# A change to a kernel

A Trainium2 kernel in Tile for eight cores. Each change is traced through the code before it is run; then its result is given, and at the end why.

## The inputs

From the reference program:

~~~python
kernel_name = 'mk_recurrent_d2_jaxref_r8_0e0e1d'
~~~

The reference program's inputs, by name, type and shape, before any split over the cores:

~~~text
L0_attn_x: bfloat16 [4, 1024, 128]
L0_attn_Wk: bfloat16 [128, 128]
L0_attn_Wq: bfloat16 [128, 128]
L0_attn_Wv: bfloat16 [128, 128]
L0_attn_Wa: bfloat16 [128, 128]
L0_attn_Wb: bfloat16 [128, 128]
L0_ffn_w1_w: bfloat16 [512, 128]
L0_ffn_w1_s: bfloat16 [512]
L0_ffn_w2_w: bfloat16 [512, 128]
L0_ffn_w2_s: bfloat16 [512]
L0_ffn_h1_w: bfloat16 [512, 512]
L0_ffn_h1_s: bfloat16 [512]
L0_ffn_h2_w: bfloat16 [512, 512]
L0_ffn_h2_s: bfloat16 [512]
L0_ffn_w3_w: bfloat16 [128, 512]
L0_ffn_w3_s: bfloat16 [128]
L1_attn_Wq: bfloat16 [128, 512]
L1_attn_bq: bfloat16 [512]
L1_attn_Wk: bfloat16 [128, 512]
L1_attn_bk: bfloat16 [512]
L1_attn_Wv: bfloat16 [128, 512]
L1_attn_bv: bfloat16 [512]
L1_attn_Wo: bfloat16 [512, 128]
L1_attn_bo: bfloat16 [128]
L1_attn_alpha: bfloat16 [8, 64]
L1_attn_aug_param: bfloat16 [1, 8, 64]
L1_attn_ln_scale: bfloat16 [128]
L1_attn_ln_bias: bfloat16 [128]
L1_ffn_W_qkv: bfloat16 [128, 384]
L1_ffn_b_qkv: bfloat16 [384]
L1_ffn_W_gate: bfloat16 [128, 8]
L1_ffn_b_gate: bfloat16 [8]
L1_ffn_W_experts: bfloat16 [8, 128, 128]
L1_ffn_b_experts: bfloat16 [8, 128]
~~~

## The kernel

This version passes the check below.

~~~python
from contextlib import ExitStack
import concourse.tile as tile
import concourse.bass as bass
from concourse import mybir
from concourse.libnrt import PhysicalAddress, get_dma_mask_from_physical, logical_to_physical_core_id
from concourse.kernels.custom_comms.operand import DstId, remote_transfer
AF = mybir.ActivationFunctionType
ALU = mybir.AluOpType
AX = mybir.AxisListType
ENG = mybir.EngineType
F32 = mybir.dt.float32
BF = mybir.dt.bfloat16
I32 = mybir.dt.int32
U32 = mybir.dt.uint32
UNSAFE = 4096.0 * 8.0
def input_shard_spec():
    return {"L0_attn_x": (("core_a", "core_b"), "hbm", None)}
def kernel(tc, ins, outs):
    nc = tc.nc
    V, S, G, T = nc.vector, nc.scalar, nc.gpsimd, nc.tensor
    out = outs[0].rearrange("b s d -> (b s) d").rearrange("(r p) d -> p r d", p=128)
    x = ins["L0_attn_x"]
    def bc(ap, shape):
        return ap.to_broadcast(shape)
    with tc.sbuf_pool(name="cst", bufs=1) as cp, tc.sbuf_pool(name="wrk", bufs=2) as wp, \
            ExitStack() as l0x, tc.psum_pool(name="ps", bufs=3) as ps, \
            tc.psum_pool(name="pm", bufs=2) as pmp:
        def sb(name, shape, dt=BF):
            return cp.tile(shape, dt, name=name)
        l0p = l0x.enter_context(tc.sbuf_pool(name="l0", bufs=1))
        def sb0(name, shape, dt=BF):
            return l0p.tile(shape, dt, name=name)
        def psS():
            return ps.tile([128, 2, 512], F32, name="psS", tag="S")
        def psm(shape=(128, 512), dt=F32):
            return pmp.tile(list(shape), dt, name="psm", tag="m")
        xin = sb("xin", [128, 4, 128])
        nc.sync.dma_start(out=xin[:], in_=x[0].rearrange("(t p) d -> p t d", t=4))
        wz = sb("wz", [128, 512])
        V.memset(wz[:], 0.0)
        eps0 = sb("eps0", [128, 1], F32)
        V.memset(eps0[:], 1e-5)
        junk = sb("junk", [128, 4], F32)
        def load(eng, name, shape, src, dt=BF, mk=sb):
            t = mk("w_" + name, shape, dt)
            eng.dma_start(out=t[:], in_=src)
            return t
        r4 = "(p c) i -> p c i"
        w1n = load(S, "w1", [128, 4, 128], ins["L0_ffn_w1_w"].rearrange(r4, c=4), mk=sb0)
        w2n = load(S, "w2", [128, 4, 128], ins["L0_ffn_w2_w"].rearrange(r4, c=4), mk=sb0)
        S.activation(junk[:, 0:1], eps0[:], AF.Sqrt)
        wq0 = load(nc.sync, "wq0", [128, 128], ins["L0_attn_Wq"][:, :], mk=sb0)
        wa0 = load(nc.sync, "wa0", [128, 128], ins["L0_attn_Wa"][:, :], mk=sb0)
        wk0 = load(nc.sync, "wk0", [128, 128], ins["L0_attn_Wk"][:, :], mk=sb0)
        h1n = load(nc.sync, "h1", [128, 4, 512], ins["L0_ffn_h1_w"].rearrange(r4, c=4), mk=sb0)
        scb = sb("scb", [128, 5, 4])
        for k, nm in enumerate(["w1_s", "w2_s"]):
            nc.sync.dma_start(out=scb[:, k, :], in_=ins["L0_ffn_" + nm].rearrange("(p c) -> p c", c=4))
        wb0 = load(nc.sync, "wb0", [128, 128], ins["L0_attn_Wb"][:, :], mk=sb0)
        wv0 = load(nc.sync, "wv0", [128, 128], ins["L0_attn_Wv"][:, :], mk=sb0)
        for k, nm in ((2, "h1_s"), (3, "h2_s")):
            nc.sync.dma_start(out=scb[:, k, :], in_=ins["L0_ffn_" + nm].rearrange("(p c) -> p c", c=4))
        h2n = load(nc.sync, "h2", [128, 4, 512], ins["L0_ffn_h2_w"].rearrange(r4, c=4), mk=sb0)
        w3n = load(nc.sync, "w3", [128, 512], ins["L0_ffn_w3_w"][:, :], mk=sb0)
        nc.sync.dma_start(out=scb[:, 4, 0:1], in_=ins["L0_ffn_w3_s"].rearrange("(p c) -> p c", c=1))
        wqkv = load(nc.sync, "wqkv", [128, 384], ins["L1_ffn_W_qkv"][:, :])
        rows = sb("rows", [1, 1024])
        R_BQKV, R_BG, R_LS, R_LB, R_BO = 0, 384, 512, 640, 768
        for off, src in [(R_BQKV, ins["L1_ffn_b_qkv"]), (R_BG, ins["L1_ffn_b_gate"]), (R_LS, ins["L1_attn_ln_scale"]),
                         (R_LB, ins["L1_attn_ln_bias"]), (R_BO, ins["L1_attn_bo"])]:
            n = src.shape[0]
            nc.sync.dma_start(out=rows[0:1, off:off + n], in_=src[None, :])
        pcb = sb("pcb", [128, 5, 4])
        for k, src in enumerate([ins["L1_attn_bq"], ins["L1_attn_bk"], ins["L1_attn_bv"]]):
            nc.sync.dma_start(out=pcb[:, k, :], in_=src.rearrange("(p c) -> p c", c=4))
        nc.sync.dma_start(out=pcb[:, 3, :], in_=ins["L1_attn_alpha"].rearrange("h d -> (h d)").rearrange("(p c) -> p c", c=4))
        nc.sync.dma_start(out=pcb[:, 4, :], in_=ins["L1_attn_aug_param"].rearrange("o h d -> (o h d)").rearrange("(p c) -> p c", c=4))
        wq1 = load(nc.sync, "wq1", [128, 512], ins["L1_attn_Wq"][:, :])
        wk1 = load(nc.sync, "wk1", [128, 512], ins["L1_attn_Wk"][:, :])
        wv1 = load(nc.sync, "wv1", [128, 512], ins["L1_attn_Wv"][:, :])
        wg = load(nc.sync, "wg", [128, 8], ins["L1_ffn_W_gate"][:, :])
        we = load(nc.sync, "we", [128, 8, 128], ins["L1_ffn_W_experts"].rearrange("e d f -> d e f"))
        wo = load(nc.sync, "wo", [128, 4, 128], ins["L1_attn_Wo"].rearrange(r4, c=4))
        bexp = load(nc.sync, "bexp", [8, 128], ins["L1_ffn_b_experts"][:, :])
        ident = sb("ident", [128, 128])
        G.memset(ident[:], 1.0)
        G.affine_select(out=ident[:], in_=ident[:], compare_op=ALU.is_equal, fill=0.0, base=0, pattern=[[-1, 128]], channel_multiplier=1)
        ones = sb("ones", [128, 128])
        G.memset(ones[:], 1.0)
        u = sb0("u", [128, 8, 129])
        G.memset(u[:, :, 128:129], 1.0)
        mhalf = sb("mhalf", [128, 4], F32)
        G.memset(mhalf[:], -0.5)
        zer4 = sb("zer4", [128, 4], F32)
        G.memset(zer4[:], 0.0)
        wpad = sb("wpad", [128, 2, 16, 32])
        G.memset(wpad[:].bitcast(F32), 0.0)
        brow = sb("brow", [1, 2, 16, 32])
        G.memset(brow[:].bitcast(F32), 0.0)
        vpad = sb("vpad", [128, 8, 16, 32])
        G.memset(vpad[:].bitcast(F32), 0.0)
        G.memset(vpad[:, :, :, 8:9], 1.0)
        ind = sb("ind", [128, 8])
        G.memset(ind[:], 0.125)
        G.affine_select(out=ind[:], in_=ind[:], compare_op=ALU.is_ge, fill=0.0, base=0, pattern=[[-16, 8]], channel_multiplier=1)
        G.affine_select(out=ind[:], in_=ind[:], compare_op=ALU.is_ge, fill=0.0, base=15, pattern=[[16, 8]], channel_multiplier=-1)
        indT = sb("indT", [8, 128])
        G.memset(indT[:], 1.0)
        G.affine_select(out=indT[:], in_=indT[:], compare_op=ALU.is_ge, fill=0.0, base=0, pattern=[[1, 128]], channel_multiplier=-16)
        G.affine_select(out=indT[:], in_=indT[:], compare_op=ALU.is_ge, fill=0.0, base=15, pattern=[[-1, 128]], channel_multiplier=16)
        sel = sb("sel", [8, 8, 128])
        G.memset(sel[:], 1.0)
        G.affine_select(out=sel[:], in_=sel[:], compare_op=ALU.is_equal, fill=0.0, base=0, pattern=[[-1, 8], [0, 128]], channel_multiplier=1)
        iota = sb("iota", [128, 4, 8], F32)
        G.iota(iota[:], pattern=[[0, 4], [1, 8]], base=0, channel_multiplier=0, allow_small_or_imprecise_dtypes=True)
        peerN = sb("peerN", [128, 512])
        peerT = sb("peerT", [128, 512])
        sin = sb("sin", [128, 4], F32)
        gath = sb("gath", [128, 4, 8, 4, 32])
        def evac(eng, dst, src):
            if eng is V:
                V.tensor_copy(dst, src)
            else:
                S.copy(dst, src)
        def transp(dst, blocks, eng):
            pt = psm((128, len(blocks), 128), BF)
            for k, b in enumerate(blocks):
                T.transpose(pt[:, k, :], b, ident[:])
            evac(eng, dst, pt[:])
        with tc.collective(replica_groups=[list(range(8))], shared_outs=[peerN[:], peerT[:], sin[:], gath[:]], sems=7) as cc:
            sem_n, sem_x, sem_s = cc.sems[0:3]
            sem_g = cc.sems[3:7]
            def arms(engines=(ENG.Pool,), n=128):
                for arm in tc.SwitchCoreId(list(engines), n=n):
                    r = arm.logical % 8
                    base = arm.logical % 128 - r
                    odd = arm.node_id_4 & 1 if n == 512 else 0
                    def to(k, arm=arm, base=base, odd=odd):
                        ph = logical_to_physical_core_id(base + k, odd, trn_type="TRN2")
                        pa = PhysicalAddress.from_phys(ph)
                        return [DstId(rid=arm.pa.rid, pnc=pa.pnc)], get_dma_mask_from_physical(arm.pa.phys % 128, ph)
                    yield r, to
            def swap(src, dst, sem):
                for r, to in arms():
                    d, m = to(r ^ 1)
                    cc.remote_dma_fused([remote_transfer(dst_ids=d, dma_engine_mask=m, remote_sem=sem.sem, src=src(r), dst=dst[:])])
                cc.wait_inc(sem, 16, acquire=[dst[:]])
            warm = psS()
            for k in range(8):
                T.matmul(warm[:, k % 2, :], wz[:, 0:128], wz[:], start=True, stop=True)
            def ln_stats(src, st, mv):
                for t in range(4):
                    V.bn_stats(st[:, t, :], src(t))
                    V.bn_aggr(mv[:, t, :], st[:, t, :])
            def ln_apply(src, dst, mv, rs, nmr):
                S.activation(rs[:], mv[:, :, 1], AF.Sqrt, bias=eps0[:])
                V.reciprocal(rs[:], rs[:])
                V.scalar_tensor_tensor(nmr[:], mv[:, :, 0], -1.0, rs[:], ALU.mult, ALU.mult)
                for t in range(4):
                    if t < 2:
                        V.tensor_scalar(dst(t), src(t), mv[:, t, 0:1], rs[:, t:t + 1], ALU.subtract, ALU.mult)
                    else:
                        S.activation(dst(t), src(t), AF.Identity, bias=nmr[:, t:t + 1], scale=rs[:, t:t + 1])
            def small(n):
                return sb("st" + n, [128, 4, 6], F32), sb("mv" + n, [128, 4, 2], F32), sb("rs" + n, [128, 4], F32), sb("nmr" + n, [128, 4], F32)
            xn0 = sb0("xn0", [128, 4, 128])
            xnT = sb("xnT", [128, 512])
            st, mv, rs, nmr = small("0")
            ln_stats(lambda t: xin[:, t, :], st, mv)
            ln_apply(lambda t: xin[:, t, :], lambda t: xn0[:, t, :], mv, rs, nmr)
            S.activation(junk[:, 1:2], rs[:, 0:1], AF.Tanh)
            w12T = sb0("w12T", [128, 8, 128])
            transp(w12T[:, 0:4, :], [w1n[:, c, :] for c in range(4)], V)
            transp(w12T[:, 4:8, :], [w2n[:, c, :] for c in range(4)], V)
            transp(xnT[:].rearrange("d (t p) -> d t p", t=4), [xn0[:, t, :] for t in range(4)], V)
            swap(lambda r: xnT[:], peerN, sem_n)
            pm = psm()
            T.matmul(pm[:, 0:128], wa0[:], wq0[:], start=True, stop=True)
            bT = sb0("bT", [128, 128])
            S.copy(bT[:], pm[:, 0:128])
            pm = psm()
            T.matmul(pm[:, 0:128], bT[:], wk0[:], start=True, stop=True)
            amat = sb0("amat", [128, 128])
            S.copy(amat[:], pm[:, 0:128])
            scf = sb("scf", [128, 6, 4], F32)
            V.tensor_copy(scf[:, 0:2, :], scb[:, 0:2, :])
            V.tensor_scalar(scf[:, 0, :], scf[:, 0, :], 0.5, None, ALU.mult)
            V.tensor_tensor(scf[:, 1, :], scf[:, 0, :], scf[:, 1, :], ALU.mult)
            h0 = sb0("h0", [128, 4, 512])
            def ffn1(c):
                pa = psS()
                T.matmul(pa[:, 0, :], w12T[:, c, :], xnT[:], start=True, stop=True)
                T.matmul(pa[:, 1, :], w12T[:, 4 + c, :], xnT[:], start=True, stop=True)
                sa = wp.tile([128, 512], F32, name="sa", tag="sa")
                S.activation(sa[:], pa[:, 0, :], AF.Tanh, scale=scf[:, 0, c:c + 1])
                V.scalar_tensor_tensor(sa[:], sa[:], 1.0, pa[:, 0, :], ALU.add, ALU.mult)
                V.scalar_tensor_tensor(h0[:, c, :], pa[:, 1, :], scf[:, 1, c:c + 1], sa[:], ALU.mult, ALU.mult)
            ffn1(0)
            pm = psm()
            T.matmul(pm[:], amat[:], xnT[:], start=True, stop=True)
            tT = sb0("tT", [128, 512])
            S.copy(tT[:], pm[:])
            ffn1(1)
            def big_T(wn, name, engs):
                wT = sb0(name, [128, 4, 512])
                for c in range(4):
                    transp(wT[:, c, :].rearrange("p (o f) -> p o f", o=4), [wn[:, o, c::4] for o in range(4)], engs[c])
                return wT
            halvesN = (xnT, peerN)
            prs = []
            def scores(t):
                e = psS()
                for j in range(2):
                    T.matmul(e[:, j, :], tT[:, t * 128:(t + 1) * 128], halvesN[j][:], start=True, stop=True)
                ef = e[:].rearrange("p a b -> p (a b)")
                nm = wp.tile([128, 1], F32, name="nm", tag="nm")
                V.tensor_reduce(nm[:], ef, AX.X, ALU.max, negate=True)
                pr = sb0(f"pr{t}", [128, 1024])
                S.activation(pr[:], ef, AF.Exp, bias=nm[:])
                prs.append(pr)
            ffn1(2)
            ffn1(3)
            h1T = big_T(h1n, "h1T", (S, S, S, S))
            for t in range(4):
                scores(t)
            wbT = sb("wbT", [128, 128])
            transp(wbT[:][:, None, :], [wb0[:]], S)
            pm = psm()
            T.matmul(pm[:, 0:128], wv0[:], wbT[:], start=True, stop=True)
            wvb = sb("wvb", [128, 128])
            S.copy(wvb[:], pm[:, 0:128])
            for hh in range(2):
                pm = psm((128, 4, 128))
                for t in range(4):
                    T.matmul(pm[:, t, :], halvesN[hh][:, t * 128:(t + 1) * 128], wvb[:], start=True, stop=True)
                evac(S if hh == 0 else V, u[:, hh * 4:hh * 4 + 4, 0:128], pm[:])
            V.tensor_copy(scf[:, 2:4, :], scb[:, 2:4, :])
            V.tensor_copy(scf[:, 4, 0:1], scb[:, 4, 0:1])
            h2T = big_T(h2n, "h2T", (V, V, V, V))
            w3s = sb0("w3s", [128, 512])
            G.tensor_scalar(w3s[:], w3n[:], scf[:, 4, 0:1], None, ALU.mult)
            w3T = sb0("w3T", [128, 4, 128])
            transp(w3T[:], [w3s[:, c::4] for c in range(4)], V)
            def hidden(src, wT, k, name):
                h = sb0(name, [128, 4, 512])
                for c2 in range(2):
                    pa = psS()
                    for j in range(2):
                        co = 2 * c2 + j
                        for c in range(4):
                            T.matmul(pa[:, j, :], wT[:, c, co * 128:(co + 1) * 128], src[:, c, :], start=(c == 0), stop=(c == 3))
                    for j in range(2):
                        co = 2 * c2 + j
                        S.activation(h[:, co, :], pa[:, j, :], AF.Gelu, scale=scf[:, k, co:co + 1])
                return h
            hA = hidden(h0, h1T, 2, "hA")
            sraw = sb0("sraw", [128, 4, 128], F32)
            def attn_out(t):
                prT = wp.tile([128, 8, 128], BF, name="prT", tag="prT")
                transp(prT[:], [prs[t][:, k * 128:(k + 1) * 128] for k in range(8)], V)
                so = psm((128, 129))
                for k in range(8):
                    T.matmul(so[:], prT[:, k, :], u[:, k, :], start=(k == 0), stop=(k == 7))
                ri = wp.tile([128, 1], F32, name="ri", tag="ri")
                V.reciprocal(ri[:], so[:, 128:129])
                V.tensor_scalar(sraw[:, t, :], so[:, 0:128], ri[:], 0.5, ALU.mult, ALU.mult)
            for t in range(4):
                attn_out(t)
            hB = hidden(hA, h2T, 3, "hB")
            gp = psm((128, 4, 128))
            for t in range(4):
                for c in range(4):
                    T.matmul(gp[:, t, :], hB[:, c, t * 128:(t + 1) * 128], w3T[:, c, :], start=(c == 0), stop=(c == 3))
            gth = sb0("gth", [128, 4, 128], F32)
            S.activation(gth[:], gp[:], AF.Tanh, scale=0.5)
            S.activation(junk[:, 2:3], gth[:, 0, 0:1], AF.Square)
            sg = sb0("sg", [128, 4, 128], F32)
            V.tensor_tensor(sg[:], gp[:], sraw[:], ALU.mult)
            x1 = sb("x1", [128, 4, 128], F32)
            for a_ in range(2):
                sl = slice(2 * a_, 2 * a_ + 2)
                V.scalar_tensor_tensor(x1[:, sl, :], gth[:, sl, :], 1.0, sg[:, sl, :], ALU.add, ALU.mult)
                V.tensor_tensor(x1[:, sl, :], x1[:, sl, :], xin[:, sl, :], ALU.add)
            pcf = sb("pcf", [128, 5, 4], F32)
            G.tensor_copy(pcf[:], pcb[:])
            dec = sb("dec", [128, 4], F32)
            S.activation(dec[:], pcf[:, 3, :], AF.Tanh, scale=0.5)
            omd = sb("omd", [128, 4], F32)
            G.tensor_scalar(omd[:], dec[:], -0.5, 0.5, ALU.mult, ALU.add)
            G.tensor_scalar(dec[:], dec[:], 0.5, 0.5, ALU.mult, ALU.add)
            haug = sb("haug", [128, 4], F32)
            G.tensor_scalar(haug[:], pcf[:, 4, :], 0.5, 0.0, ALU.mult, ALU.add)
            woh = sb("woh", [128, 4, 128])
            G.tensor_scalar(woh[:], wo[:], 0.5, None, ALU.mult)
            wom = sb("wom", [128, 4, 128])
            for c in range(4):
                G.tensor_scalar(wom[:, c, :], wo[:, c, :], omd[:, c:c + 1], None, ALU.mult)
            G.tensor_copy(wpad[:, :, :, 0:8], wqkv[:, 0:256].rearrange("p (s h d) -> p s h d", s=2, d=8))
            G.tensor_copy(brow[:, :, :, 0:8], rows[0:1, 0:256].rearrange("p (s h d) -> p s h d", s=2, d=8))
            G.memset(brow[:, 1, :, 8:9], 1.0)
            wsq = sb("wsq", [128, 256])
            G.tensor_tensor(wsq[:], wqkv[:, 0:256], wqkv[:, 0:256], ALU.mult)
            bsq = sb("bsq", [1, 256], F32)
            G.tensor_tensor(bsq[:], rows[0:1, 0:256], rows[0:1, 0:256], ALU.mult)
            pm = psm()
            for k in range(8):
                T.matmul(pm[:, k:k + 1], brow[0:1].rearrange("p s h d -> p (s h d)")[:, k * 128:(k + 1) * 128], ones[0:1, 0:1], start=True, stop=True)
            bpad = sb("bpad", [128, 8], F32)
            V.tensor_copy(bpad[:], pm[:, 0:8])
            isq8 = 8.0 ** -0.5
            V.tensor_scalar(bpad[:, 0:4], bpad[:, 0:4], isq8, None, ALU.mult)
            pm = psm()
            T.matmul(pm[0:1, 0:256], ones[:, 0:1], wsq[:], start=True, stop=True)
            nrm = sb("nrm", [1, 64], F32)
            V.tensor_reduce(nrm[:, 0:32], pm[0:1, 0:256].rearrange("p (h d) -> p h d", d=8), AX.X, ALU.add)
            V.tensor_reduce(nrm[:, 32:64], bsq[:].rearrange("p (h d) -> p h d", d=8), AX.X, ALU.add)
            V.tensor_scalar(nrm[:, 0:32], nrm[:, 0:32], 162.0, None, ALU.mult)
            V.scalar_tensor_tensor(nrm[:, 0:32], nrm[:, 32:64], 5.1, nrm[:, 0:32], ALU.mult, ALU.add)
            V.tensor_tensor(nrm[:, 0:16], nrm[:, 0:16], nrm[:, 16:32], ALU.mult)
            flag = sb("flag", [1, 1], I32)
            bmx = sb("bmx", [1, 1], F32)
            V.tensor_reduce(bmx[:], nrm[:, 0:16], AX.X, ALU.max)
            V.tensor_scalar(flag[:], bmx[:], UNSAFE, None, ALU.is_gt)
            unsafe = nc.values_load(flag[0:1, 0:1], engines=(ENG.PE, ENG.DVE), min_val=0, max_val=1)
            pm = psm()
            T.matmul(pm[:, 0:256], ones[0:1, 0:128], rows[0:1, R_LS:R_LS + 256], start=True, stop=True)
            lsb = sb("lsb", [128, 256], F32)
            V.tensor_scalar(lsb[:], pm[:, 0:256], 0.5, None, ALU.mult)
            pm = psm()
            for c in range(4):
                T.matmul(pm[0:1, 0:128], ones[:, 0:1], wo[:, c, :], start=(c == 0), stop=(c == 3))
            bo2 = sb("bo2", [1, 128])
            V.scalar_tensor_tensor(bo2[:], pm[0:1, 0:128], 0.5, rows[0:1, R_BO:R_BO + 128], ALU.mult, ALU.add)
            xn1 = sb("xn1", [128, 4, 128])
            st1, mv1, rs1, nmr1 = small("1")
            ln_stats(lambda t: x1[:, t, :], st1, mv1)
            ln_apply(lambda t: x1[:, t, :], lambda t: xn1[:, t, :], mv1, rs1, nmr1)
            pt = psm((128, 512), BF)
            for t in range(4):
                T.transpose(pt[:, t * 128:(t + 1) * 128], xn1[:, t, :], ident[:])
            xT = sb("xT", [128, 512])
            V.tensor_copy(xT[:, 0:256], pt[:, 0:256])
            S.copy(xT[:, 256:512], pt[:, 256:512])
            S.activation(junk[:, 3:4], xT[:, 511:512], AF.Exp)
            swap(lambda r: xT[:], peerT, sem_x)
            qf = [sb(f"qf{g}", [128, 512]) for g in range(4)]
            kf = [sb(f"kf{g}", [128, 1024]) for g in range(4)]
            halves = (xT, peerT)
            def proj_q(g, eng=V):
                pm = psm()
                T.matmul(pm[:], wpad[:, 0, 4 * g:4 * g + 4, :], xT[:], start=True, stop=True)
                if eng is V:
                    V.tensor_scalar(qf[g][:], pm[:], isq8, bpad[:, g:g + 1], ALU.mult, ALU.add)
                else:
                    S.activation(qf[g][:], pm[:], AF.Identity, bias=bpad[:, g:g + 1], scale=isq8)
            def proj_k(g, hh):
                pm = psm()
                T.matmul(pm[:], wpad[:, 1, 4 * g:4 * g + 4, :], halves[hh][:], start=True, stop=True)
                V.tensor_scalar(kf[g][:, hh * 512:(hh + 1) * 512], pm[:], bpad[:, 4 + g:5 + g], None, ALU.add)
            def proj_v(hh):
                pm = psm()
                for t in range(4):
                    T.matmul(pm[:, t * 128:(t + 1) * 128], halves[hh][:, t * 128:(t + 1) * 128], wqkv[:, 256:384], start=True, stop=True)
                V.tensor_copy(vpad[:, hh * 4:hh * 4 + 4, :, 0:8], pm[:].rearrange("p (t h d) -> p t h d", t=4, d=8))
            def guard(g):
                with tc.If(unsafe > 0):
                    if g == 0:
                        proj_k(0, 1)
                    e = psm()
                    for t in range(4):
                        mt = wp.tile([128, 4, 32], BF, name="mt", tag="mt")
                        nm2 = wp.tile([128, 2], F32, name="nm2", tag="nm2")
                        V.memset(mt[:], 0.0)
                        for hh in range(4):
                            for j in range(2):
                                T.matmul(e[:], qf[g][32 * hh:32 * hh + 32, t * 128:(t + 1) * 128],
                                         kf[g][32 * hh:32 * hh + 32, j * 512:(j + 1) * 512], start=True, stop=True,
                                         tile_position=(32 * hh, 0))
                                V.tensor_reduce(nm2[:, j:j + 1], e[:], AX.X, ALU.max, negate=True)
                            V.tensor_tensor(mt[:, hh, 8:9], nm2[:, 0:1], nm2[:, 1:2], ALU.min)
                        T.matmul(e[:, 0:128], mt[:].rearrange("p a b -> p (a b)"), ident[:], start=True, stop=True)
                        V.tensor_tensor(qf[g][:, t * 128:(t + 1) * 128], qf[g][:, t * 128:(t + 1) * 128], e[:, 0:128], ALU.add)
            l0x.close()
            ppool = l0x.enter_context(tc.sbuf_pool(name="pp", bufs=22))
            s1 = sb("s1", [128, 4, 128], F32)
            moe = sb("moe", [128, 4, 128], F32)
            q1 = sb("q1", [128, 4, 512])
            qk = sb("qk", [128, 4, 512])
            th = sb("th", [128, 4, 512])
            vv = sb("vv", [128, 4, 512])
            stt = sb("stt", [128, 4, 512])
            y = sb("y", [128, 4, 512])
            ab = sb("ab", [128, 512])
            xs = [sb(f"xs{e}", [128, 512]) for e in range(8)]
            se = sb("se", [128, 4], F32)
            oT = [sb(f"oT{g}", [128, 512]) for g in range(4)]
            xo = sb("xo", [128, 4, 4, 32])
            def st_q1(c):
                pm = psm()
                T.matmul(pm[:], wq1[:, c::4], xT[:], start=True, stop=True)
                V.tensor_scalar(q1[:, c, :], pm[:], pcf[:, 0, c:c + 1], None, ALU.add)
            def st_qk(c):
                pm = psm()
                T.matmul(pm[:], wk1[:, c::4], xT[:], start=True, stop=True)
                V.scalar_tensor_tensor(qk[:, c, :], pm[:], pcf[:, 1, c:c + 1], q1[:, c, :], ALU.add, ALU.mult)
            def st_th(c):
                S.activation(th[:, c, :], q1[:, c, :], AF.Tanh, scale=haug[:, c:c + 1])
            ex = sb("ex", [128, 8, 8], F32)
            atg = sb("atg", [128, 8, 8])
            gate = sb("gate", [128, 4, 8], F32)
            atcT = sb("atcT", [8, 2, 512])
            atT, cT = atcT[:, 0, :], atcT[:, 1, :]
            def st_sc():
                sc = psm((128, 8, 8))
                for t in range(4):
                    for c in range(4):
                        T.matmul(sc[:, t, :], qk[:, c, t * 128:(t + 1) * 128], ind[:], start=(c == 0), stop=(c == 3))
                for t in range(4):
                    T.matmul(sc[:, 4 + t, :], xT[:, t * 128:(t + 1) * 128], wg[:], start=True, stop=False)
                    T.matmul(sc[:, 4 + t, :], ones[0:1, 0:128], rows[0:1, R_BG:R_BG + 8], start=False, stop=True)
                mx = wp.tile([128, 8], F32, name="mx8", tag="mx8")
                V.tensor_reduce(mx[:], sc[:], AX.X, ALU.max)
                V.tensor_tensor(ex[:], sc[:], bc(mx[:][:, :, None], [128, 8, 8]), ALU.subtract)
            def st_sm():
                S.activation(ex[:], ex[:], AF.Exp)
                mx = wp.tile([128, 8], F32, name="mx8", tag="mx8")
                V.tensor_reduce(mx[:], ex[:], AX.X, ALU.add)
                V.reciprocal(mx[:], mx[:])
                V.tensor_tensor(atg[:, 0:4, :], ex[:, 0:4, :], bc(mx[:, 0:4][:, :, None], [128, 4, 8]), ALU.mult)
                V.tensor_tensor(gate[:], ex[:, 4:8, :], bc(mx[:, 4:8][:, :, None], [128, 4, 8]), ALU.mult)
            def st_T8():
                pt = psm((8, 2, 512), BF)
                for h in range(2):
                    for t in range(4):
                        T.transpose(pt[:, h, t * 128:(t + 1) * 128], atg[:, 4 * h + t, :], ident[:])
                V.tensor_copy(atcT[:], pt[:])
            def st_ab():
                pm = psm()
                T.matmul(pm[:], indT[:], atT, start=True, stop=True)
                V.tensor_copy(ab[:], pm[:])
            def st_vv(c):
                pm = psm()
                T.matmul(pm[:], wv1[:, c::4], xT[:], start=True, stop=True)
                V.scalar_tensor_tensor(vv[:, c, :], pm[:], pcf[:, 2, c:c + 1], ab[:], ALU.add, ALU.mult)
            def st_scan(c):
                V.tensor_tensor_scan(stt[:, c, :], bc(dec[:, c:c + 1], [128, 512]), vv[:, c, :], 0.0, ALU.mult, ALU.add)
                V.tensor_copy(se[:, c:c + 1], stt[:, c, 511:512])
            def st_send():
                swap(lambda r: (zer4 if r % 2 else se)[:], sin, sem_s)
            def st_scan2(c):
                V.tensor_tensor_scan(stt[:, c, :], bc(dec[:, c:c + 1], [128, 512]), vv[:, c, :], sin[:, c:c + 1], ALU.mult, ALU.add)
                G.tensor_tensor(y[:, c, :], stt[:, c, :], q1[:, c, :], ALU.mult)
            def st_top():
                top = sb("top", [128, 4, 8], F32)
                tix = sb("tix", [128, 4, 8], U32)
                for t in range(4):
                    V.max(top[:, t, :], gate[:, t, :])
                    V.max_index(tix[:, t, :], top[:, t, :], gate[:, t, :])
                tif = sb("tif", [128, 4, 2], F32)
                V.tensor_copy(tif[:], tix[:, :, 0:2])
                eq = sb("eq", [128, 2, 4, 8], F32)
                for k in range(2):
                    V.tensor_tensor(eq[:, k], iota[:], bc(tif[:, :, k:k + 1], [128, 4, 8]), ALU.is_equal)
                    G.tensor_tensor(eq[:, k], eq[:, k], bc(top[:, :, k:k + 1], [128, 4, 8]), ALU.mult)
                G.tensor_tensor(atg[:, 4:8, :], eq[:, 0], eq[:, 1], ALU.add)
            def st_xs(e):
                pm = psm()
                T.matmul(pm[:], sel[:, e, :], cT, start=True, stop=True)
                V.tensor_tensor(xs[e][:], pm[:], xT[:], ALU.mult)
            def st_moe():
                pm = psm((128, 4, 128))
                for t in range(4):
                    tsl = slice(t * 128, (t + 1) * 128)
                    T.matmul(pm[:, t, :], cT[:, tsl], bexp[:], start=True, stop=False)
                    T.matmul(pm[:, t, :], ones[0:1, 0:128], rows[0:1, 256:384], start=False, stop=False)
                    for e in range(8):
                        T.matmul(pm[:, t, :], xs[e][:, tsl], we[:, e, :], start=False, stop=(e == 7))
                V.tensor_copy(moe[:], pm[:])
            st2, mv2, rs2, _ = small("2")
            po_box = []
            def st_po():
                po = psm((128, 4, 128))
                for t in range(4):
                    tsl = slice(t * 128, (t + 1) * 128)
                    for c in range(4):
                        T.matmul(po[:, t, :], y[:, c, tsl], wom[:, c, :], start=(c == 0), stop=False)
                        T.matmul(po[:, t, :], th[:, c, tsl], woh[:, c, :], start=False, stop=False)
                    T.matmul(po[:, t, :], ones[0:1, 0:128], bo2[:], start=False, stop=True)
                ln_stats(lambda t: po[:, t, :], st2, mv2)
                V.tensor_scalar(rs2[:], mv2[:, :, 1], 1e-6, None, ALU.add)
                G.tensor_tensor(rs2[:], rs2[:], mhalf[:], ALU.pow)
                po_box.append(po)
            def st_s1():
                for t in range(4):
                    V.tensor_scalar(s1[:, t, :], po_box[0][:, t, :], mv2[:, t, 0:1], rs2[:, t:t + 1], ALU.subtract, ALU.mult)
                G.tensor_tensor(s1[:], s1[:], bc(lsb[:, 0:128][:, None, :], [128, 4, 128]), ALU.mult)
                G.tensor_tensor(s1[:], s1[:], bc(lsb[:, 128:256][:, None, :], [128, 4, 128]), ALU.add)
            fs = [sb(f"f{g}", [128, 4, 4, 8], F32) for g in range(4)]
            tgs = [sb(f"tg{g}", [128, 4, 32], F32) for g in range(4)]
            def fin_a(g):
                dsl = slice(32 * g, 32 * g + 32)
                pt = psm((128, 4, 4, 32), BF)
                for t in range(4):
                    T.transpose(pt[:, t].rearrange("p a b -> p (a b)"), oT[g][:, t * 128:(t + 1) * 128], ident[:])
                ri = wp.tile([128, 4, 4], F32, name="ri16", tag="ri16")
                V.reciprocal(ri[:], pt[:, :, :, 8])
                V.tensor_tensor(fs[g][:], pt[:, :, :, 0:8], bc(ri[:][:, :, :, None], [128, 4, 4, 8]), ALU.mult)
                ff = fs[g][:].rearrange("p t a b -> p t (a b)")
                V.tensor_tensor(ff, ff, moe[:, :, dsl], ALU.add)
            def fin_b(g):
                dsl = slice(32 * g, 32 * g + 32)
                ff = fs[g][:].rearrange("p t a b -> p t (a b)")
                S.activation(tgs[g][:], ff, AF.Tanh, scale=0.5)
                V.tensor_tensor(ff, ff, s1[:, :, dsl], ALU.mult)
                V.scalar_tensor_tensor(tgs[g][:], tgs[g][:], 1.0, ff, ALU.add, ALU.mult)
                V.tensor_tensor(xo[:, g], tgs[g][:], x1[:, :, dsl], ALU.add)
                for r, to in arms((ENG.Pool, ENG.SP), n=512):
                    d, m = to(0)
                    cc.remote_dma_fused([remote_transfer(dst_ids=d, dma_engine_mask=m, remote_sem=sem_g[g].sem,
                                                         src=xo[:, g], dst=gath[:, g, r])])
                    if r == 0:
                        cc.wait_inc(sem_g[g], 16 * 4 + 8 * 4, acquire=[gath[:, g]])
                        nc.sync.dma_start(out=out[:, :, dsl], in_=gath[:, g].rearrange("p r t d -> p (r t) d"))
            L = lambda f, *a: (lambda: f(*a))
            plan = {
                0: [L(proj_v, 0), L(st_q1, 0)],
                1: [L(proj_k, 0, 1), L(st_qk, 0)],
                2: [L(proj_v, 1), L(st_q1, 1)],
                3: [L(st_qk, 1), L(proj_q, 1), L(st_th, 0)],
                4: [L(proj_k, 1, 0), L(st_q1, 2), L(st_th, 1)],
                5: [L(proj_k, 1, 1)],
                6: [L(st_qk, 2)],
                7: [L(st_q1, 3), L(st_th, 2)],
                8: [L(st_qk, 3)],
                9: [st_sc, L(proj_q, 2), L(st_th, 3)],
                10: [st_sm, L(proj_k, 2, 0)],
                11: [L(proj_k, 2, 1), st_top],
                12: [st_T8],
                13: [st_ab],
                14: [L(st_vv, 0)],
                15: [L(st_vv, 1), L(st_scan, 0)],
                16: [L(st_vv, 2), L(st_scan, 1)],
                17: [L(st_vv, 3), L(st_xs, 0), L(st_scan, 2)],
                18: [L(st_xs, 1), L(proj_q, 3), L(st_scan, 3), st_send],
                19: [L(proj_k, 3, 0), L(st_xs, 2), L(st_xs, 3)],
                20: [L(proj_k, 3, 1), L(st_xs, 4), L(st_scan2, 0)],
                21: [L(st_xs, 5), L(st_scan2, 1)],
                22: [L(st_xs, 6), L(st_scan2, 2)],
                23: [L(st_xs, 7), L(st_scan2, 3)],
                24: [st_moe],
                25: [st_po],
                26: [L(fin_a, 0), st_s1],
                27: [L(fin_a, 1)],
                28: [L(fin_a, 2), L(fin_b, 0)],
                29: [L(fin_b, 1)],
                30: [L(fin_b, 2)],
            }
            pv_plan = {}
            for g in range(3):
                for i in range(4):
                    pv_plan[8 * g + 5 + i] = [8 * g + 2 * i, 8 * g + 2 * i + 1]
            pv_plan.update({28: [24, 25], 29: [26, 27, 28], 30: [29], 31: [30]})
            wins = [(g, k) for g in range(4) for k in range(8)]
            NW = len(wins)
            accs = {}
            def emit_qk(j):
                g, k = wins[j]
                if k == 0:
                    guard(g)
                s_ = [psS(), psS()]
                for hp in (1, 0):
                    for i in range(2):
                        hh = 2 * hp + i
                        T.matmul(s_[hp][:, i, :], kf[g][32 * hh:32 * hh + 32, k * 128:(k + 1) * 128], qf[g][32 * hh:32 * hh + 32, :],
                                 start=True, stop=True, tile_position=(32 * hh, 0))
                return s_
            def emit_pv(j, pp):
                g, k = wins[j]
                if g not in accs:
                    accs[g] = psm()
                for hh in range(4):
                    T.matmul(accs[g][32 * hh:32 * hh + 32, :], vpad[:, k, 4 * g + hh, :], pp[hh // 2][:, hh % 2, :], start=(k == 0), stop=(k == 7),
                             tile_position=(0, 32 * hh))
                if k == 7:
                    if g < 3:
                        V.tensor_copy(oT[g][:], accs[g][:])
                    else:
                        V.tensor_copy(oT[g][:, 0:256], accs[g][:, 0:256])
                        S.copy(oT[g][:, 256:512], accs[g][:, 256:512])
            def emit_exp(s_):
                p_ = ppool.tile([128, 2, 512], BF, name="p_", tag="p_")
                S.activation(p_[:], s_[:], AF.Exp)
                return p_
            with tc.manual_schedule(engines={ENG.PE, ENG.Activation, ENG.DVE}):
                proj_q(0, S)
                proj_k(0, 0)
                cur = emit_qk(0)
                pps = {}
                for j in range(NW):
                    p0 = emit_exp(cur[0])
                    nxt = emit_qk(j + 1) if j + 1 < NW else None
                    p1 = emit_exp(cur[1])
                    pps[j] = (p0, p1)
                    for w in pv_plan.get(j, ()):
                        emit_pv(w, pps.pop(w))
                    for f in plan.get(j, ()):
                        f()
                    cur = nxt
                emit_pv(NW - 1, pps.pop(NW - 1))
                fin_a(3)
                fin_b(3)
~~~

## The check

Each version is built for the chip and then run in the instruction-level simulator with its race detector on. The run must end, and the outputs must be finite and agree with the reference within bounds. A version can fail by a data race, a semaphore race, a deadlock, NaN or inf, wrong values, a read of memory that it has not written, or a refusal by the build. The simulator fills memory that was never written with NaN and refuses most reads of bytes that still belong to an earlier tile. Tile gives a tile its slot at its first write; tiles of one tag take their slots in the order in which the code first writes them, while other ready work may be reordered; a deadlock over slots is found when the kernel is built.

## Change 1, to the kernel above

~~~diff
--- before.py
+++ after.py
@@ -13,6 +13,7 @@
 I32 = mybir.dt.int32
 U32 = mybir.dt.uint32
 UNSAFE = 4096.0 * 8.0
+PIECES = ((0, 1), (2,), (3,))
 def input_shard_spec():
     return {"L0_attn_x": (("core_a", "core_b"), "hbm", None)}
 def kernel(tc, ins, outs):
@@ -116,7 +117,7 @@
         peerN = sb("peerN", [128, 512])
         peerT = sb("peerT", [128, 512])
         sin = sb("sin", [128, 4], F32)
-        gath = sb("gath", [128, 4, 8, 4, 32])
+        gath = [sb(f"gath{i}", [128, 8, 4, 32 * len(gs)]) for i, gs in enumerate(PIECES)]
         def evac(eng, dst, src):
             if eng is V:
                 V.tensor_copy(dst, src)
@@ -127,9 +128,9 @@
             for k, b in enumerate(blocks):
                 T.transpose(pt[:, k, :], b, ident[:])
             evac(eng, dst, pt[:])
-        with tc.collective(replica_groups=[list(range(8))], shared_outs=[peerN[:], peerT[:], sin[:], gath[:]], sems=7) as cc:
+        with tc.collective(replica_groups=[list(range(8))], shared_outs=[peerN[:], peerT[:], sin[:]] + [t[:] for t in gath], sems=3 + len(PIECES)) as cc:
             sem_n, sem_x, sem_s = cc.sems[0:3]
-            sem_g = cc.sems[3:7]
+            sem_g = cc.sems[3:]
             def arms(engines=(ENG.Pool,), n=128):
                 for arm in tc.SwitchCoreId(list(engines), n=n):
                     r = arm.logical % 8
@@ -309,6 +310,8 @@
             V.tensor_copy(bpad[:], pm[:, 0:8])
             isq8 = 8.0 ** -0.5
             V.tensor_scalar(bpad[:, 0:4], bpad[:, 0:4], isq8, None, ALU.mult)
+            mrow = sb("mrow", [128, 3, 512], F32)
+            G.tensor_copy(mrow[:], bc(bpad[:, 1:4][:, :, None], [128, 3, 512]))
             pm = psm()
             T.matmul(pm[0:1, 0:256], ones[:, 0:1], wsq[:], start=True, stop=True)
             nrm = sb("nrm", [1, 64], F32)
@@ -322,6 +325,11 @@
             V.tensor_reduce(bmx[:], nrm[:, 0:16], AX.X, ALU.max)
             V.tensor_scalar(flag[:], bmx[:], UNSAFE, None, ALU.is_gt)
             unsafe = nc.values_load(flag[0:1, 0:1], engines=(ENG.PE, ENG.DVE), min_val=0, max_val=1)
+            zrow = sb0("zrow", [128, 512])
+            G.memset(zrow[:].bitcast(F32), 0.0)
+            dpow = sb("dpow", [128, 4, 512])
+            for c in range(4):
+                V.tensor_tensor_scan(dpow[:, c, :], bc(dec[:, c:c + 1], [128, 512]), zrow[:], 1.0, ALU.mult, ALU.add)
             pm = psm()
             T.matmul(pm[:, 0:256], ones[0:1, 0:128], rows[0:1, R_LS:R_LS + 256], start=True, stop=True)
             lsb = sb("lsb", [128, 256], F32)
@@ -350,7 +358,7 @@
                 pm = psm()
                 T.matmul(pm[:], wpad[:, 0, 4 * g:4 * g + 4, :], xT[:], start=True, stop=True)
                 if eng is V:
-                    V.tensor_scalar(qf[g][:], pm[:], isq8, bpad[:, g:g + 1], ALU.mult, ALU.add)
+                    V.scalar_tensor_tensor(qf[g][:], pm[:], isq8, mrow[:, g - 1, :], ALU.mult, ALU.add)
                 else:
                     S.activation(qf[g][:], pm[:], AF.Identity, bias=bpad[:, g:g + 1], scale=isq8)
             def proj_k(g, hh):
@@ -362,24 +370,28 @@
                 for t in range(4):
                     T.matmul(pm[:, t * 128:(t + 1) * 128], halves[hh][:, t * 128:(t + 1) * 128], wqkv[:, 256:384], start=True, stop=True)
                 V.tensor_copy(vpad[:, hh * 4:hh * 4 + 4, :, 0:8], pm[:].rearrange("p (t h d) -> p t h d", t=4, d=8))
-            def guard(g):
+            def guard():
                 with tc.If(unsafe > 0):
-                    if g == 0:
-                        proj_k(0, 1)
-                    e = psm()
-                    for t in range(4):
-                        mt = wp.tile([128, 4, 32], BF, name="mt", tag="mt")
-                        nm2 = wp.tile([128, 2], F32, name="nm2", tag="nm2")
-                        V.memset(mt[:], 0.0)
-                        for hh in range(4):
-                            for j in range(2):
-                                T.matmul(e[:], qf[g][32 * hh:32 * hh + 32, t * 128:(t + 1) * 128],
-                                         kf[g][32 * hh:32 * hh + 32, j * 512:(j + 1) * 512], start=True, stop=True,
-                                         tile_position=(32 * hh, 0))
-                                V.tensor_reduce(nm2[:, j:j + 1], e[:], AX.X, ALU.max, negate=True)
-                            V.tensor_tensor(mt[:, hh, 8:9], nm2[:, 0:1], nm2[:, 1:2], ALU.min)
-                        T.matmul(e[:, 0:128], mt[:].rearrange("p a b -> p (a b)"), ident[:], start=True, stop=True)
-                        V.tensor_tensor(qf[g][:, t * 128:(t + 1) * 128], qf[g][:, t * 128:(t + 1) * 128], e[:, 0:128], ALU.add)
+                    for g in range(4):
+                        if g > 0:
+                            proj_q(g)
+                            proj_k(g, 0)
+                        proj_k(g, 1)
+                        e = psm()
+                        for t in range(4):
+                            tsl = slice(t * 128, (t + 1) * 128)
+                            mt = wp.tile([128, 4, 32], BF, name="mt", tag="mt")
+                            nm2 = wp.tile([128, 2], F32, name="nm2", tag="nm2")
+                            V.memset(mt[:], 0.0)
+                            for hh in range(4):
+                                for j in range(2):
+                                    T.matmul(e[:], qf[g][32 * hh:32 * hh + 32, tsl], kf[g][32 * hh:32 * hh + 32, j * 512:(j + 1) * 512],
+                                             start=True, stop=True, tile_position=(32 * hh, 0))
+                                    V.tensor_reduce(nm2[:, j:j + 1], e[:], AX.X, ALU.max, negate=True)
+                                V.tensor_tensor(mt[:, hh, 8:9], nm2[:, 0:1], nm2[:, 1:2], ALU.min)
+                            T.matmul(e[:, 0:128], mt[:].rearrange("p a b -> p (a b)"), ident[:], start=True, stop=True)
+                            dst = qf[0][:, tsl] if g == 0 else mrow[:, g - 1, tsl]
+                            V.tensor_tensor(dst, dst, e[:, 0:128], ALU.add)
             l0x.close()
             ppool = l0x.enter_context(tc.sbuf_pool(name="pp", bufs=22))
             s1 = sb("s1", [128, 4, 128], F32)
@@ -390,11 +402,11 @@
             vv = sb("vv", [128, 4, 512])
             stt = sb("stt", [128, 4, 512])
             y = sb("y", [128, 4, 512])
+            wos = sb("wos", [128, 4, 128])
             ab = sb("ab", [128, 512])
             xs = [sb(f"xs{e}", [128, 512]) for e in range(8)]
             se = sb("se", [128, 4], F32)
             oT = [sb(f"oT{g}", [128, 512]) for g in range(4)]
-            xo = sb("xo", [128, 4, 4, 32])
             def st_q1(c):
                 pm = psm()
                 T.matmul(pm[:], wq1[:, c::4], xT[:], start=True, stop=True)
@@ -442,14 +454,17 @@
                 pm = psm()
                 T.matmul(pm[:], wv1[:, c::4], xT[:], start=True, stop=True)
                 V.scalar_tensor_tensor(vv[:, c, :], pm[:], pcf[:, 2, c:c + 1], ab[:], ALU.add, ALU.mult)
+            def st_pq(c):
+                G.tensor_tensor(dpow[:, c, :], dpow[:, c, :], q1[:, c, :], ALU.mult)
             def st_scan(c):
                 V.tensor_tensor_scan(stt[:, c, :], bc(dec[:, c:c + 1], [128, 512]), vv[:, c, :], 0.0, ALU.mult, ALU.add)
-                V.tensor_copy(se[:, c:c + 1], stt[:, c, 511:512])
+                G.tensor_copy(se[:, c:c + 1], stt[:, c, 511:512])
+                G.tensor_tensor(y[:, c, :], stt[:, c, :], q1[:, c, :], ALU.mult)
             def st_send():
                 swap(lambda r: (zer4 if r % 2 else se)[:], sin, sem_s)
-            def st_scan2(c):
-                V.tensor_tensor_scan(stt[:, c, :], bc(dec[:, c:c + 1], [128, 512]), vv[:, c, :], sin[:, c:c + 1], ALU.mult, ALU.add)
-                G.tensor_tensor(y[:, c, :], stt[:, c, :], q1[:, c, :], ALU.mult)
+            def st_wos():
+                for c in range(4):
+                    G.tensor_scalar(wos[:, c, :], wom[:, c, :], sin[:, c:c + 1], None, ALU.mult)
             def st_top():
                 top = sb("top", [128, 4, 8], F32)
                 tix = sb("tix", [128, 4, 8], U32)
@@ -484,6 +499,7 @@
                     tsl = slice(t * 128, (t + 1) * 128)
                     for c in range(4):
                         T.matmul(po[:, t, :], y[:, c, tsl], wom[:, c, :], start=(c == 0), stop=False)
+                        T.matmul(po[:, t, :], dpow[:, c, tsl], wos[:, c, :], start=False, stop=False)
                         T.matmul(po[:, t, :], th[:, c, tsl], woh[:, c, :], start=False, stop=False)
                     T.matmul(po[:, t, :], ones[0:1, 0:128], bo2[:], start=False, stop=True)
                 ln_stats(lambda t: po[:, t, :], st2, mv2)
@@ -495,65 +511,69 @@
                     V.tensor_scalar(s1[:, t, :], po_box[0][:, t, :], mv2[:, t, 0:1], rs2[:, t:t + 1], ALU.subtract, ALU.mult)
                 G.tensor_tensor(s1[:], s1[:], bc(lsb[:, 0:128][:, None, :], [128, 4, 128]), ALU.mult)
                 G.tensor_tensor(s1[:], s1[:], bc(lsb[:, 128:256][:, None, :], [128, 4, 128]), ALU.add)
-            fs = [sb(f"f{g}", [128, 4, 4, 8], F32) for g in range(4)]
-            tgs = [sb(f"tg{g}", [128, 4, 32], F32) for g in range(4)]
-            def fin_a(g):
-                dsl = slice(32 * g, 32 * g + 32)
-                pt = psm((128, 4, 4, 32), BF)
-                for t in range(4):
-                    T.transpose(pt[:, t].rearrange("p a b -> p (a b)"), oT[g][:, t * 128:(t + 1) * 128], ident[:])
-                ri = wp.tile([128, 4, 4], F32, name="ri16", tag="ri16")
+            fs = [sb(f"f{i}", [128, 4, 4 * len(gs), 8], F32) for i, gs in enumerate(PIECES)]
+            tgs = [sb(f"tg{i}", [128, 4, 32 * len(gs)], F32) for i, gs in enumerate(PIECES)]
+            xo = [sb(f"xo{i}", [128, 4, 32 * len(gs)]) for i, gs in enumerate(PIECES)]
+            def fin_a(i):
+                gs = PIECES[i]
+                ng = len(gs)
+                dsl = slice(32 * gs[0], 32 * (gs[-1] + 1))
+                pt = psm((128, 4, 4 * ng, 32), BF)
+                for t in range(4):
+                    for k, g in enumerate(gs):
+                        T.transpose(pt[:, t, 4 * k:4 * k + 4].rearrange("p a b -> p (a b)"), oT[g][:, t * 128:(t + 1) * 128], ident[:])
+                ri = wp.tile([128, 4, 4 * ng], F32, name="ri16", tag=f"ri16_{ng}")
                 V.reciprocal(ri[:], pt[:, :, :, 8])
-                V.tensor_tensor(fs[g][:], pt[:, :, :, 0:8], bc(ri[:][:, :, :, None], [128, 4, 4, 8]), ALU.mult)
-                ff = fs[g][:].rearrange("p t a b -> p t (a b)")
+                V.tensor_tensor(fs[i][:], pt[:, :, :, 0:8], bc(ri[:][:, :, :, None], [128, 4, 4 * ng, 8]), ALU.mult)
+                ff = fs[i][:].rearrange("p t a b -> p t (a b)")
                 V.tensor_tensor(ff, ff, moe[:, :, dsl], ALU.add)
-            def fin_b(g):
-                dsl = slice(32 * g, 32 * g + 32)
-                ff = fs[g][:].rearrange("p t a b -> p t (a b)")
-                S.activation(tgs[g][:], ff, AF.Tanh, scale=0.5)
+            def fin_b(i):
+                gs = PIECES[i]
+                dsl = slice(32 * gs[0], 32 * (gs[-1] + 1))
+                ff = fs[i][:].rearrange("p t a b -> p t (a b)")
+                S.activation(tgs[i][:], ff, AF.Tanh, scale=0.5)
                 V.tensor_tensor(ff, ff, s1[:, :, dsl], ALU.mult)
-                V.scalar_tensor_tensor(tgs[g][:], tgs[g][:], 1.0, ff, ALU.add, ALU.mult)
-                V.tensor_tensor(xo[:, g], tgs[g][:], x1[:, :, dsl], ALU.add)
+                V.scalar_tensor_tensor(tgs[i][:], tgs[i][:], 1.0, ff, ALU.add, ALU.mult)
+                V.tensor_tensor(xo[i][:], tgs[i][:], x1[:, :, dsl], ALU.add)
                 for r, to in arms((ENG.Pool, ENG.SP), n=512):
                     d, m = to(0)
-                    cc.remote_dma_fused([remote_transfer(dst_ids=d, dma_engine_mask=m, remote_sem=sem_g[g].sem,
-                                                         src=xo[:, g], dst=gath[:, g, r])])
+                    cc.remote_dma_fused([remote_transfer(dst_ids=d, dma_engine_mask=m, remote_sem=sem_g[i].sem,
+                                                         src=xo[i][:], dst=gath[i][:, r])])
                     if r == 0:
-                        cc.wait_inc(sem_g[g], 16 * 4 + 8 * 4, acquire=[gath[:, g]])
-                        nc.sync.dma_start(out=out[:, :, dsl], in_=gath[:, g].rearrange("p r t d -> p (r t) d"))
+                        cc.wait_inc(sem_g[i], 16 * 4 + 8 * 4, acquire=[gath[i][:]])
+                        nc.sync.dma_start(out=out[:, :, dsl], in_=gath[i][:].rearrange("p r t d -> p (r t) d"))
             L = lambda f, *a: (lambda: f(*a))
             plan = {
                 0: [L(proj_v, 0), L(st_q1, 0)],
-                1: [L(proj_k, 0, 1), L(st_qk, 0)],
+                1: [L(proj_k, 0, 1), L(st_qk, 0), L(st_pq, 0)],
                 2: [L(proj_v, 1), L(st_q1, 1)],
-                3: [L(st_qk, 1), L(proj_q, 1), L(st_th, 0)],
-                4: [L(proj_k, 1, 0), L(st_q1, 2), L(st_th, 1)],
-                5: [L(proj_k, 1, 1)],
-                6: [L(st_qk, 2)],
-                7: [L(st_q1, 3), L(st_th, 2)],
-                8: [L(st_qk, 3)],
-                9: [st_sc, L(proj_q, 2), L(st_th, 3)],
-                10: [st_sm, L(proj_k, 2, 0)],
-                11: [L(proj_k, 2, 1), st_top],
-                12: [st_T8],
-                13: [st_ab],
-                14: [L(st_vv, 0)],
-                15: [L(st_vv, 1), L(st_scan, 0)],
-                16: [L(st_vv, 2), L(st_scan, 1)],
-                17: [L(st_vv, 3), L(st_xs, 0), L(st_scan, 2)],
-                18: [L(st_xs, 1), L(proj_q, 3), L(st_scan, 3), st_send],
-                19: [L(proj_k, 3, 0), L(st_xs, 2), L(st_xs, 3)],
-                20: [L(proj_k, 3, 1), L(st_xs, 4), L(st_scan2, 0)],
-                21: [L(st_xs, 5), L(st_scan2, 1)],
-                22: [L(st_xs, 6), L(st_scan2, 2)],
-                23: [L(st_xs, 7), L(st_scan2, 3)],
-                24: [st_moe],
-                25: [st_po],
-                26: [L(fin_a, 0), st_s1],
-                27: [L(fin_a, 1)],
-                28: [L(fin_a, 2), L(fin_b, 0)],
+                3: [L(st_qk, 1), L(st_q1, 2), L(st_th, 0), L(st_pq, 1)],
+                4: [L(st_qk, 2), L(st_q1, 3), L(st_th, 1), L(st_pq, 2)],
+                5: [L(proj_q, 1), L(st_th, 2), L(st_pq, 3)],
+                6: [L(proj_k, 1, 0)],
+                7: [L(st_qk, 3), L(st_th, 3)],
+                8: [st_sc],
+                9: [st_sm, L(proj_q, 2), L(proj_k, 1, 1)],
+                10: [st_top],
+                11: [L(proj_k, 2, 0), st_T8],
+                12: [st_ab, L(proj_k, 2, 1)],
+                13: [L(st_vv, 0)],
+                14: [L(st_vv, 1), L(st_scan, 0)],
+                15: [L(proj_k, 3, 0), L(st_scan, 1)],
+                16: [L(st_vv, 2)],
+                17: [L(st_vv, 3), L(st_scan, 2)],
+                18: [L(st_xs, 0), L(st_scan, 3), st_send],
+                19: [L(st_xs, 1), L(st_xs, 2)],
+                20: [L(st_xs, 3), L(proj_q, 3), st_wos],
+                21: [L(st_xs, 4)],
+                22: [st_po],
+                23: [st_s1, L(st_xs, 5)],
+                24: [L(st_xs, 6)],
+                25: [L(st_xs, 7), L(proj_k, 3, 1)],
+                26: [st_moe],
+                27: [L(fin_a, 0)],
+                28: [L(fin_b, 0), L(fin_a, 1)],
                 29: [L(fin_b, 1)],
-                30: [L(fin_b, 2)],
             }
             pv_plan = {}
             for g in range(3):
@@ -565,8 +585,6 @@
             accs = {}
             def emit_qk(j):
                 g, k = wins[j]
-                if k == 0:
-                    guard(g)
                 s_ = [psS(), psS()]
                 for hp in (1, 0):
                     for i in range(2):
@@ -594,6 +612,7 @@
             with tc.manual_schedule(engines={ENG.PE, ENG.Activation, ENG.DVE}):
                 proj_q(0, S)
                 proj_k(0, 0)
+                guard()
                 cur = emit_qk(0)
                 pps = {}
                 for j in range(NW):
@@ -607,5 +626,5 @@
                         f()
                     cur = nxt
                 emit_pv(NW - 1, pps.pop(NW - 1))
-                fin_a(3)
-                fin_b(3)
+                fin_a(2)
+                fin_b(2)
~~~

### Trace

1. The diff, in order.
   - `PIECES = ((0, 1), (2,), (3,))`: the output goes out in three pieces.
   - `gath` becomes three tiles with widths 64, 32 and 32. `shared_outs` lists them, and `sems` falls from 7 to 6.
   - `mrow` [128,3,512] F32 is filled by Pool from `bpad[:, 1:4]`.
   - `zrow` (pool l0) and `dpow` [128,4,512] are new, filled by memset and by VectorE scans.
   - `proj_q` on VectorE adds `mrow[:, g - 1, :]` instead of a per-partition bias.
   - `guard` becomes one If over four groups and writes `mrow` for g > 0.
   - `wos` is new. `xo`, `fs` and `tgs` are per piece, with tag `ri16_{ng}`.
   - `st_scan2` goes. `st_pq` and `st_wos` come, `se` and `y` are written by Pool in `st_scan`, and `st_po` gains a matmul.
   - The plan is reordered, and the tail calls `fin_a(2)` and `fin_b(2)`.

2. Gather pieces. `fin_b(0)` has dsl 0:64, `xo[0]` is [128,4,64] and `gath[0][:, r]` is [128,4,64]. The store views `gath[0]` as [128,32,64] against `out[:, :, 0:64]`, also [128,32,64]. Pieces 1 and 2 take 64:96 and 96:128, so all 128 columns are covered once.
   Does `16 * 4 + 8 * 4` still fit a wider piece? `swap` waits for 16 both for [128,512] bf16 and for [128,4] F32, so the count goes by the engine mask and not by bytes. `cc.sems[3:]` of six gives three semaphores, indexed 0 to 2. This closes.

3. `fin_a(0)` in PSUM. `pt` is [128,4,8,32] BF: 1024 × 2 = 2048 bytes, exactly one bank. Each transpose fills `pt[:, t, 4 * k:4 * k + 4]`, 128 contiguous slots starting on a 4-byte boundary, the aligned case in the Trainium skill's PSUM page. Eight transposes cover t = 0..3 and k = 0..1. `oT[0]` is written at j = 8 and `oT[1]` at j = 16, with `fin_a(0)` at 27; `oT[2]` is written at 24 and read at 28. `moe` is written at 26. All of these precede their reads.

4. `mrow` and `proj_q`. `bpad[:, 0:4]` is scaled by `isq8` before the Pool copy reads columns 1:4. Then `pm * isq8 + mrow[:, g-1]` equals the old formula for g = 1, 2, 3; group 0 takes the ScalarE branch, so index -1 is never used. One input is PSUM and the other SBUF, within VectorE's one-PSUM-input limit. Pool touches SBUF only.

5. Guard. Does the If contain an engine other than those of `values_load`, PE and DVE? `proj_q(g)` defaults to V, `proj_k` uses V, and memset, reduce, min and add are V; the rest are matmuls. None is foreign.
   If it is taken: for g = 1, `qf[1]` and `kf[1]` are written, then `e`, and `mrow[:, 0, tsl]` receives the negative maxima. The plan later recomputes `qf[1]` from that `mrow`. If it is skipped, `qf[1]` and the rest are written by the plan before use. `peerT` is already acquired by the second `swap`. Closed.

6. Are keys and queries ready when read? `emit_qk(j + 1)` comes before plan[j].
   - qk(4) is emitted at j = 3; `proj_k(0,1)` is at 1.
   - qk(8) at 7: `proj_q(1)` at 5, `proj_k(1,0)` at 6. qk(12) at 11: `proj_k(1,1)` at 9.
   - qk(16) at 15: 9 and 11. qk(20) at 19: 12.
   - qk(24) at 23: `proj_q(3)` at 20, `proj_k(3,0)` at 15. qk(28) at 27: `proj_k(3,1)` at 25.

   Every write precedes its read.

7. Recurrence algebra. The old scan began at `sin`, so state t equals the local state plus dec^(t+1)·sin. The `dpow` scan starts at 1.0 with a zero addend, giving dec, dec², and so on: the right exponent at column 0. `dec` already holds its final 0.5·tanh + 0.5 when it is read. `st_pq` multiplies by `q1`, and `wos` holds `wom` scaled by `sin[p, c]`. The contraction runs over the partition, so `dpow @ wos` adds exactly the missing term. Even cores receive `zer4`, giving zero. `zrow` is cleared as 256 F32 words, which is all 512 bf16, before its reads and before `l0x.close()`.

8. Order of that chain. `q1(c)` comes at 0, 2, 3, 4 and `st_pq` at 1, 3, 4, 5. `st_qk` is at 1, 3, 4, 7, and `st_sc` at 8. Then `st_sm` 9, `st_top` 10, `st_T8` 11, `st_ab` 12; `st_vv` 13, 14, 16, 17; `st_scan` 14, 15, 17, 18; send 18, `st_wos` 20, `st_po` 22. `th` finishes at 7. The xs calls run 18..25, before `st_moe` at 26. None is late.

9. `se` is now written by Pool, and Pool issues the transfer reading it. Is that ordered? The GPSIMD page warns that queue position is no completion barrier. But `se` is a Tile tile, and the transfer is a traced read of it; Tile derives a read-after-write semaphore from the access, as for `zer4`, also a Pool write. The same tracking orders `y`, `dpow` and `wos` before the PE reads.

10. Slots of tag `m` (two). `accs[2]` lives from j = 21 to 24. `st_po` takes the other slot at 22 and its last reader is `st_s1` at 23. Does anything ask for a third between? Plan 23 is `[st_s1, L(st_xs, 5)]`: s1 first, so xs5 waits for a release already ahead of it on VectorE. emit_pv at 23 reuses `accs[2]`, and qk uses tag S. `st_s1` waits on Pool's pow, which waits on `ln_stats`, already issued; Pool's wait for `sin` needs only the peer's send. No cycle. `accs[3]` from 28 leaves one slot for `fin_a(1)` and `fin_a(2)`, each closed within its call. Under the If, `e` and one projection tile fit two slots.

11. The `pp` lag and `pv_plan` are unchanged. SBUF grows by about 12 KiB (mrow 6, dpow 4, wos 1, zrow 1), and the large tiles listed sum to well below 208 KiB.

12. Weighing. No fault was met. The riskiest new access is `po` held beside `accs[2]`, closed by `23: [st_s1, L(st_xs, 5)]`; next is Pool's `se` feeding the remote transfer, closed by the tracked dependency. The forecast is a pass, with some doubt left for tiles first written inside the If.

Verdict before the run: it passes the check (chance of passing: 83 in 100).

### Result

The version passed the check.

## Why change 1 passed

A near version deadlocked:

~~~text
concourse.bass_interp.DeadlockException: Deadlock detected!
Tile psm_2154 (needed by I-2155, InstMatmult from kernel.py::483) is waiting for a slot of tag 'm' of pool 'pm' (bufs=2); all of that tag's slots are held by psm_2043, psm_2073.
If the tiles on a line above must be live at the same time, raise bufs= for their tag or give some of them another tag.
Core 0, ins I-2156, InstTensorTensor from kernel.py::484 deadlocked waiting for instruction I-2155, InstMatmult from kernel.py::483 to complete in instruction I-2156
Core 0, ins I-2157, InstTensorScalarPtr from kernel.py::511 deadlocked waiting for instruction I-2156, InstTensorTensor from kernel.py::484 to start in instruction I-2157
[cut]
~~~

From that version to this one:

~~~diff
--- before.py
+++ after.py
@@ -568,5 +568,5 @@
                 21: [L(st_xs, 4)],
                 22: [st_po],
-                23: [L(st_xs, 5), st_s1],
+                23: [st_s1, L(st_xs, 5)],
                 24: [L(st_xs, 6)],
                 25: [L(st_xs, 7), L(proj_k, 3, 1)],
~~~

The tight place is tag `m` of pool `pm`, which has two slots. With `g = 2`, `pv_plan[8 * g + 5 + i]` runs trips 21 to 24, so `accs[2]` holds one slot until `V.tensor_copy(oT[g][:], accs[g][:])` at trip 24. `22: [st_po]` takes the other, and `po` stays live until `st_s1` reads `po_box[0]`. A third `psm()` can be had only after `st_s1`.

The printed line `23: [st_s1, L(st_xs, 5)]` puts those last reads ahead of the next request on VectorE, whose order is fixed by `tc.manual_schedule`. The wait of `st_xs(5)` is then for a release already ahead of it.

The near version had `[L(st_xs, 5), st_s1]`. Its message shows `psm_2154`, needed by matmul I-2155, waiting while `psm_2043` and `psm_2073` hold both slots. I-2156, a TensorTensor, waits for I-2155, and I-2157, a TensorScalarPtr, waits for I-2156 to start. Counted from the hunk headers of change 1, lines 483 and 484 are the matmul and the product of `st_xs`, and line 511 is the `tensor_scalar` of `st_s1`, so these are `st_xs(5)` and the first read in `st_s1`. The message prints the holders as ids only; by the code, the two tiles of the tag still live there are `accs[2]` and `po`. The slot limit comes from the message and `bufs=2`; the liveness comes from the code. How a chip would run the passing version is not run.

The trace in hindsight. Step 10 decided it: it named `accs[2]` and `po` as the two holders and `[st_s1, L(st_xs, 5)]` as the line that closes it, which the near version's message supports.

One clause there is false: "`accs[3]` from 28 leaves one slot for `fin_a(1)` and `fin_a(2)`". That holds for `fin_a(1)`, but `emit_pv(NW - 1, ...)` copies out both halves of `accs[3]` before `fin_a(2)` is called, so `accs[3]` does not restrict that call.

Step 11 counts the growth rightly, 6 + 4 + 1 + 1 = 12 KiB, but "well below 208 KiB" rests on no printed sum; the result settles that the build found space. The doubt about tiles first written inside the If is settled for the check too.

To carry over. When work is reordered under a fixed engine order, list the tiles of each tag still live at every new request. With both slots held under such an order, the last read of one must stand, on its engine, ahead of any instruction that waits for the third tile.
